# A change to a kernel

A Trainium2 kernel in Tile for eight cores. Each change is traced through the code before it is run; then its result is given, and at the end why.

## The inputs

From the reference program:

~~~python
kernel_name = 'mk_flamingo_gated_d1_seqx_r2_74310a'
~~~

The reference program's inputs, by name, type and shape, before any split over the cores:

~~~text
x: bfloat16 [16, 512, 512]
ctx_1024: bfloat16 [16, 512, 512]
g_xattn: bfloat16 [1]
g_ffn: bfloat16 [1]
L0_ffn_w1: bfloat16 [2048, 512]
L0_ffn_b1: bfloat16 [2048]
L0_ffn_w2: bfloat16 [512, 2048]
L0_ffn_b2: bfloat16 [512]
~~~

## The kernel

This version passes the check below.

~~~python
import concourse.bass as bass
import concourse.tile as tile
from concourse import mybir
from concourse.libnrt import PhysicalAddress, get_dma_mask_from_physical, logical_to_physical_core_id
from concourse.masks import make_identity
F32 = mybir.dt.float32
BF = mybir.dt.bfloat16
F16 = mybir.dt.float16
U16 = mybir.dt.uint16
ALU = mybir.AluOpType
ACTF = mybir.ActivationFunctionType
GROUP8 = [list(range(8))]
SC = 2.0**116
FLOOR = 2.0**-6
EDGE = 16.0 * 1.0325
NT = 8
L_LO, L_HI = 1e-20, 1e20
def input_shard_spec():
    ax = ("core_a", "core_b", "hbm")
    return {
        "L0_ffn_w1": (ax, None),
        "L0_ffn_w2": (None, ax),
    }
def kernel(tc: tile.TileContext, ins: dict, outs: list) -> None:
    nc = tc.nc
    x_d, c_d = ins["x"], ins["ctx_1024"]
    w1_d, b1_d, w2_d, b2_d = ins["L0_ffn_w1"], ins["L0_ffn_b1"], ins["L0_ffn_w2"], ins["L0_ffn_b2"]
    out_d = outs[0]
    from contextlib import ExitStack
    with ExitStack() as st:
        cp = st.enter_context(tc.sbuf_pool(name="const", bufs=1))
        wk = st.enter_context(tc.sbuf_pool(name="work", bufs=2))
        ps = st.enter_context(tc.psum_pool(name="ps", bufs=1))
        xb = cp.tile([128, NT, 512], BF, name="xb")
        cb = cp.tile([128, NT, 512], BF, name="cb")
        w1n = cp.tile([128, 2, 512], BF, name="w1n")
        w2n = cp.tile([128, 4, 256], BF, name="w2n")
        gn = cp.tile([128, 2], BF, name="gn")
        b1n = cp.tile([16, 128], BF, name="b1n")
        b2n = cp.tile([128, 512], BF, name="b2n")
        pida = nc.scalar.partition_id()
        xa = x_d[bass.ds(pida * 2, 1)].rearrange("b (i p) d -> p (b i) d", p=128)
        ca = c_d[bass.ds(pida * 2, 1)].rearrange("b (i p) d -> p (b i) d", p=128)
        nc.sync.dma_start(out=w1n[:], in_=w1_d.rearrange("(h p) d -> p h d", p=128))
        nc.scalar.dma_start(out=xb[:, 0:1], in_=xa[:, 0:1])
        nc.scalar.dma_start(out=cb[:, 0:2], in_=ca[:, 0:2])
        nc.scalar.dma_start(out=xb[:, 1:2], in_=xa[:, 1:2])
        pid = nc.sync.partition_id()
        xv = x_d[bass.ds(pid * 2, 2)].rearrange("b (i p) d -> p (b i) d", p=128)
        cv = c_d[bass.ds(pid * 2, 2)].rearrange("b (i p) d -> p (b i) d", p=128)
        nc.sync.dma_start(out=gn[:, 0:1], in_=ins["g_xattn"][:].partition_broadcast(128))
        nc.sync.dma_start(out=gn[:, 1:2], in_=ins["g_ffn"][:].partition_broadcast(128))
        nc.sync.dma_start(out=cb[:, 2:3], in_=cv[:, 2:3])
        nc.sync.dma_start(out=w2n[:], in_=w2_d.rearrange("(c p) h -> p c h", p=128))
        nc.sync.dma_start(out=xb[:, 2:4], in_=xv[:, 2:4])
        nc.sync.dma_start(out=b1n[:], in_=b1_d.rearrange("(c p) -> c p", p=128))
        nc.sync.dma_start(out=cb[:, 3:5], in_=cv[:, 3:5])
        nc.sync.dma_start(out=b2n[:], in_=b2_d[:].partition_broadcast(128))
        nc.sync.dma_start(out=xb[:, 4:8], in_=xv[:, 4:8])
        nc.sync.dma_start(out=cb[:, 5:8], in_=cv[:, 5:8])
        w2m = cp.tile([128, 2, 512], BF, name="w2m")
        nc.vector.memset(w2m[:, 0], 1.0)
        mhalf = cp.tile([128, 1], F32, name="mhalf")
        nc.gpsimd.memset(mhalf[:], -0.5)
        ident = cp.tile([128, 128], BF, name="ident")
        make_identity(nc, ident[:])
        tri = cp.tile([128, 4, 128], BF, name="tri")
        nc.vector.memset(tri[:], 1.0)
        nc.gpsimd.affine_select(out=tri[:], in_=tri[:], compare_op=ALU.is_ge, fill=0.0, base=0,
                                pattern=[[0, 4], [1, 128]], channel_multiplier=-1)
        tg = cp.tile([128, 2], F32, name="tg")
        warm = cp.tile([128, 1], F32, name="warm")
        nc.scalar.activation(warm[:], mhalf[:], ACTF.Tanh)
        bq = cp.tile([128, 512], F16, name="bq")
        vv = cp.tile([128, NT, 16, 33], BF, name="vv")
        nc.vector.memset(vv[:, :, :, 32:33], 1.0)
        w1m = cp.tile([128, 4, 256], BF, name="w1m")
        w1a = cp.tile([128, 8, 4, 256], BF, name="w1a")
        w2a = cp.tile([128, 8, 2, 512], BF, name="w2a")
        b1s = cp.tile([128, 16], F32, name="b1s")
        w2t = cp.tile([128, 2, 512], BF, name="w2t")
        w2s = cp.tile([128, 1024], BF, name="w2s")
        w2g = cp.tile([128, 1024], BF, name="w2g")
        qT = cp.tile([128, 4, NT * 128], BF, name="qT")
        kT = cp.tile([128, 4, NT * 128], BF, name="kT")
        rv = [cp.tile([128, 7, 514 if t == 6 else 512], BF, name=f"rv{t}") for t in range(NT)]
        nc.vector.memset(rv[6][:, :, 512:514], 1.0)
        ob6 = cp.tile([128, 514], BF, name="ob6")
        ov = out_d.rearrange("(r b) (i p) d -> b i p r d", b=2, p=128)
        scale = 1.0 / 32.0**0.5
        V, G, A, P = nc.vector, nc.gpsimd, nc.scalar, nc.tensor
        rcs = cp.tile([128, NT, 16], F32, name="rcs")
        def keys(t):
            lo, hi = (t // 4) * 4, (t // 4) * 4 + 3
            return [j for j in (t - 1, t, t + 1) if lo <= j <= hi]
        live, done = {}, set()
        def once(f):
            def g(*a):
                k = (f.__name__,) + tuple(v for v in a if isinstance(v, int) or v in ("q", "f"))
                if k not in done:
                    done.add(k)
                    f(*a)
            return g
        def tp(src, tag="tp", bufs=1):
            t = ps.tile([128, 4, 128], BF, name=tag, bufs=bufs)
            for k, s in enumerate(src):
                P.transpose(t[:, k], s, ident[:])
            return t
        def cols(a):
            return [a[:, k * 128:(k + 1) * 128] for k in range(4)]
        @once
        def ln_stats(tag, t, src):
            s6 = wk.tile([128, 6], F32, name="s6" + tag)
            mv = wk.tile([128, 2], F32, name="mv" + tag)
            V.bn_stats(s6[:], src)
            V.bn_aggr(mv[:], s6[:])
            live["mv" + tag, t] = mv
        @once
        def ln_rstd(tag, t):
            rs = wk.tile([128, 1], F32, name="rs" + tag)
            G.tensor_scalar(rs[:], live["mv" + tag, t][:, 1:2], 1e-5, None, op0=ALU.add)
            G.tensor_tensor(rs[:], rs[:], mhalf[:], op=ALU.pow)
            live["rs" + tag, t] = rs
        @once
        def ln_apply(tag, t, src, eng=V):
            xh = wk.tile([128, 512], BF, name="xh" + tag)
            mv, rs = live.pop(("mv" + tag, t)), live.pop(("rs" + tag, t))
            eng.tensor_scalar(xh[:], src, mv[:, 0:1], rs[:], op0=ALU.subtract, op1=ALU.mult)
            live["xh" + tag, t] = xh
        @once
        def S(t, kc):
            js = keys(t)
            n = len(js)
            s = ps.tile([128, 4, 512], F32, name="s", bufs=1)
            for jj, j in enumerate(js):
                for hh in range(4):
                    P.matmul(s[:, hh, jj * 128:(jj + 1) * 128],
                             lhsT=kT[32 * hh:32 * hh + 32, kc, j * 128:(j + 1) * 128],
                             rhs=qT[32 * hh:32 * hh + 32, kc, t * 128:(t + 1) * 128],
                             start=True, stop=True, tile_position=(32 * hh, 0))
            p = wk.tile([128, 4, 3, 128], BF, name="p", bufs=4)
            live["p", t, kc] = p[:]
            A.activation(p[:, :, 0:n], s[:].rearrange("p h (j q) -> p h j q", j=4)[:, :, 0:n], ACTF.Exp, scale=scale)
        def S2(t, kc):
            js = keys(t)
            s = ps.tile([128, 4, 512], F32, name="s", bufs=1)
            for u in range(2):
                for jj, j in enumerate(js):
                    for hh in range(4):
                        c0 = (2 * u + jj) * 128
                        P.matmul(s[:, hh, c0:c0 + 128],
                                 lhsT=kT[32 * hh:32 * hh + 32, kc + u, j * 128:(j + 1) * 128],
                                 rhs=qT[32 * hh:32 * hh + 32, kc + u, t * 128:(t + 1) * 128],
                                 start=True, stop=True, tile_position=(32 * hh, 0))
            p = wk.tile([128, 4, 4, 128], BF, name="pp", bufs=2)
            live["p", t, kc], live["p", t, kc + 1] = p[:, :, 0:2], p[:, :, 2:4]
            A.activation(p[:].rearrange("p h j q -> p h (j q)"), s[:], ACTF.Exp, scale=scale)
        @once
        def mask(t, kc, part=2):
            js = keys(t)
            n = len(js)
            p = live["p", t, kc]
            if js[0] < t and part != 1:
                G.affine_select(out=p[:, :, 0], in_=p[:, :, 0], compare_op=ALU.is_ge, fill=0.0, base=0,
                                pattern=[[0, 4], [-1, 128]], channel_multiplier=1)
            if js[-1] > t and part != 0:
                G.affine_select(out=p[:, :, n - 1], in_=p[:, :, n - 1], compare_op=ALU.is_ge, fill=0.0, base=0,
                                pattern=[[0, 4], [1, 128]], channel_multiplier=-1)
        @once
        def AV(t, kc, tag="tp", bufs=1):
            js = keys(t)
            n = len(js)
            p = live.pop(("p", t, kc))
            av = ps.tile([128, 4, 33], F32, name=tag, bufs=bufs)
            for hh in range(4):
                for jj, j in enumerate(js):
                    P.matmul(av[:, hh], lhsT=p[:, hh, jj], rhs=vv[:, j, kc * 4 + hh], start=jj == 0, stop=jj == n - 1)
            live["av", t, kc] = av
        @once
        def rcp(t, kc):
            V.reciprocal(rcs[:, t, kc * 4:kc * 4 + 4], live["av", t, kc][:, :, 32])
        @once
        def evac(t, kc):
            if kc == 0:
                live["at", t] = wk.tile([128, 512], F32, name="att")
            V.scalar_tensor_tensor(live["at", t][:, kc * 128:(kc + 1) * 128].rearrange("p (h e) -> p h e", h=4),
                                   live.pop(("av", t, kc))[:, :, 0:32], tg[:, 0:1],
                                   rcs[:, t, kc * 4:kc * 4 + 4].unsqueeze(2).broadcast_to([128, 4, 32]),
                                   op0=ALU.mult, op1=ALU.mult)
        @once
        def resA(t, eng=G):
            x1 = live["x1", t] = wk.tile([128, 512], F32, name="x1", bufs=4)
            eng.tensor_tensor(x1[:, 0:384], live["at", t][:, 0:384], xb[:, t, 0:384], op=ALU.add)
        @once
        def resB(t):
            V.tensor_tensor(live["x1", t][:, 384:512], live.pop(("at", t))[:, 384:512], xb[:, t, 384:512], op=ALU.add)
        @once
        def F1(t, pc):
            hb = wk.tile([128, 4, 128], BF, name="hb", bufs=3)
            f = ps.tile([128, 4, 128], F32, name="f1", bufs=2)
            xT = live["xT", t]
            for c in range(4):
                hc = pc * 4 + c
                for k in range(4):
                    P.matmul(f[:, c], lhsT=w1a[:, hc // 2, k, (hc % 2) * 128:(hc % 2) * 128 + 128], rhs=xT[:, k],
                             start=k == 0, stop=k == 3)
            for c in range(4):
                A.activation(hb[:, c], f[:, c], ACTF.Relu, bias=b1s[:, pc * 4 + c:pc * 4 + c + 1], scale=SC)
            live["hb", t, pc] = hb
        @once
        def Q(t, pc, n):
            if pc == 0 and n == 0:
                live["hq", t] = wk.tile([128, 16, 128], BF, name="hq")
            b = live["hb", t, pc][:].rearrange("p a b -> p (a b)")
            q = live["hq", t][:, pc * 4:pc * 4 + 4].rearrange("p a b -> p (a b)")
            if n == 0:
                live["hg", t, pc] = wk.tile([128, 512], BF, name="hg")
            g = live["hg", t, pc][:]
            if n == 0:
                V.tensor_scalar(g, b, SC * FLOOR, EDGE, op0=ALU.max, op1=ALU.mult)
            elif n == 1:
                V.tensor_scalar(g.bitcast(U16), g.bitcast(U16), 0x7F80, 0x0040, op0=ALU.bitwise_and, op1=ALU.bitwise_or)
            elif n == 2:
                V.tensor_tensor(q, b, g, op=ALU.add)
            else:
                V.tensor_tensor(q, q, g, op=ALU.subtract)
                del live["hb", t, pc], live["hg", t, pc]
        @once
        def F2(t, pc):
            if pc == 0:
                live["f2", t] = ps.tile([128, 512], F32, name="f2", bufs=1)
            for hc in range(pc * 4, pc * 4 + 4):
                P.matmul(live["f2", t][:], lhsT=live["hq", t][:, hc], rhs=w2a[:, hc // 2, hc % 2],
                         start=hc == 0, stop=hc == 15)
        @once
        def o16(t):
            o = wk.tile([128, 512], F16, name="o16")
            V.tensor_tensor(o[:], live.pop(("f2", t))[:], bq[:], op=ALU.add)
            live["o", t] = o
        @once
        def fin(t, eng):
            ob = ob6 if t == 6 else wk.tile([128, 512], BF, name="ob", bufs=4)
            eng.scalar_tensor_tensor(ob[:, 0:512], live.pop(("o", t))[:], tg[:, 1:2], live.pop(("x1", t))[:],
                                     op0=ALU.mult, op1=ALU.add)
            live["ob", t] = ob
        def send(cc, t):
            xfer(cc, t, live.pop(("ob", t))[:], rv[t][:], 2 + t, slice(0, 512))
        def xfer(cc, t, src, dst_all, n_sem, sl):
            sem = cc.sems[n_sem]
            for arm in tc.SwitchCoreId([mybir.EngineType.Pool], n=256):
                rank = arm.logical % 8
                base = arm.logical - rank
                phys = [logical_to_physical_core_id(base + r, arm.node_id_4) % 128 for r in range(8)]
                me = int(arm) % 128
                if rank:
                    dst = PhysicalAddress.from_phys(phys[0], node_id=arm.node_id_4)
                    cc.remote_dma(dst_all[:, rank - 1], src, remote_sem=sem, pid=dst.pnc,
                                  routing_id=dst.rid, dma_engine_mask=get_dma_mask_from_physical(me, phys[0]))
                else:
                    n = sum(bin(get_dma_mask_from_physical(p, me)).count("1") for p in phys[1:])
                    cc.wait_inc(sem, n, acquire=[dst_all])
            b, i = t // 4, t % 4
            nc.sync.dma_start(out=ov[b, i, :, 0, sl], in_=src[:, 0:sl.stop - sl.start])
            nc.sync.dma_start(out=ov[b, i, :, 1:8, sl], in_=dst_all[:, :, 0:sl.stop - sl.start], cond=pid < 1, cond_hint=False)
        w2f = w2t[:].rearrange("p a b -> p (a b)")
        w2q = [
            lambda: V.tensor_scalar(w2s[:], w2f, SC, None, op0=ALU.mult),
            lambda: V.tensor_scalar(w2g[:].bitcast(U16), w2f.bitcast(U16), 0x7FFF, None, op0=ALU.bitwise_and),
            lambda: V.tensor_scalar(w2g[:], w2g[:], FLOOR, SC * EDGE, op0=ALU.max, op1=ALU.mult),
            lambda: V.tensor_scalar(w2g[:].bitcast(U16), w2g[:].bitcast(U16), 0x7F80, 0x0040,
                                    op0=ALU.bitwise_and, op1=ALU.bitwise_or),
            lambda: V.tensor_tensor(w2s[:], w2s[:], w2g[:], op=ALU.add),
            lambda: V.tensor_tensor(w2s[:], w2s[:], w2g[:], op=ALU.subtract),
            lambda: V.tensor_scalar(w2m[:].rearrange("p a b -> p (a b)"), w2s[:], 1.0 / SC, 1.0 / SC,
                                    op0=ALU.mult, op1=ALU.mult),
        ]
        def kcopy(t, p, eng):
            if eng is A:
                A.activation(kT[:, :, t * 128:(t + 1) * 128], p[:], ACTF.Copy)
            else:
                V.tensor_copy(kT[:, :, t * 128:(t + 1) * 128], p[:])
        def busy(n, tag="f1", bufs=2):
            t = ps.tile([128, 512], F32, name=tag, bufs=bufs)
            for _ in range(n):
                P.matmul(t[:], lhsT=w2m[:, 0, 0:128], rhs=w2m[:, 0], start=True, stop=True)
        @once
        def ktp(t, tag="tp", bufs=1):
            live["ktp", t] = tp(cols(cb[:, t]), tag, bufs)
        @once
        def kcp(t, eng):
            kcopy(t, live.pop(("ktp", t)), eng)
        @once
        def qtp(t, tag="tp", bufs=1):
            live["qtp", t] = tp(cols(live.pop(("xhq", t))[:]), tag, bufs)
        @once
        def qcp(t):
            V.tensor_copy(qT[:, :, t * 128:(t + 1) * 128], live.pop(("qtp", t))[:])
        @once
        def xtp(t, tag="tp", bufs=1):
            live["xtp", t] = tp(cols(live.pop(("xhf", t))[:]), tag, bufs)
        @once
        def xcp(t):
            live["xT", t] = wk.tile([128, 4, 128], BF, name="xT")
            V.tensor_copy(live["xT", t][:], live.pop(("xtp", t))[:])
        @once
        def vcopy(t, eng=V):
            eng.tensor_copy(vv[:, t, :, 0:32], cb[:, t].rearrange("p (h e) -> p h e", h=16))
        ET = mybir.EngineType
        with tc.collective(replica_groups=GROUP8, shared_outs=[w1a[:], w2a[:]] + [r[:] for r in rv], sems=3 + NT) as cc, \
                tc.manual_schedule(engines={ET.PE, ET.Activation, ET.DVE, ET.Pool}):
            busy(4, "f2", 1)
            pw = [tp(cols(w1n[:, h]), "f1", 2) for h in range(2)]
            busy(2, "f2", 1)
            ln_stats("q", 0, xb[:, 0])
            ln_rstd("q", 0)
            V.tensor_copy(w1m[:, :, 0:128], pw[0][:])
            A.activation(w1m[:, :, 128:256], pw[1][:], ACTF.Copy)
            n1 = cc.remote_dma_broadcast_einops(w1a[:].rearrange("p r k f -> p r (k f)"),
                                                w1m[:].rearrange("p k f -> p (k f)"),
                                                remote_sem=cc.sems[0], repeat="R p f -> S p R f")
            ktp(0, "f2")
            ktp(1, "f1", 2)
            kcp(0, A)
            ln_apply("q", 0, xb[:, 0])
            kcp(1, V)
            A.activation(tg[:], gn[:], ACTF.Tanh)
            vcopy(0, G)
            vcopy(1, G)
            busy(1)
            qtp(0)
            qcp(0)
            S2(0, 0)
            ln_stats("q", 1, xb[:, 1])
            ln_rstd("q", 1)
            vcopy(2, G)
            pw = [tp([w2n[:, k, h * 128:(h + 1) * 128] for k in range(4)], "f1", 2) for h in range(2)]
            b1p = ps.tile([128, 16], BF, name="f1", bufs=2)
            P.transpose(b1p[:], b1n[:], ident[0:16, 0:16])
            for h in range(2):
                V.tensor_copy(w2t[:, h].rearrange("p (k c) -> p k c", k=4), pw[h][:])
            V.tensor_scalar(b1s[:], b1p[:], SC, None, op0=ALU.mult)
            ln_apply("q", 1, xb[:, 1])
            mask(0, 0)
            mask(0, 1)
            busy(4, "f2", 1)
            S2(0, 2)
            w2q[0]()
            w2q[1]()
            w2q[2]()
            qtp(1, "f2")
            qcp(1)
            ktp(2, "f1", 2)
            kcp(2, V)
            AV(0, 0)
            AV(0, 1, "f2")
            rcp(0, 0)
            rcp(0, 1)
            evac(0, 0)
            evac(0, 1)
            mask(0, 2)
            pl = live["p", 0, 3][:, :, 1]
            V.tensor_tensor(pl, pl, tri[:], op=ALU.mult)
            x10 = wk.tile([128, 512], F32, name="x1", bufs=4)
            s60 = wk.tile([128, 2, 6], F32, name="s60", bufs=1)
            live["x1", 0] = x10
            def res_half(h):
                sl = slice(h * 256, h * 256 + 256)
                V.tensor_tensor(x10[:, sl], live["at", 0][:, sl], xb[:, 0, sl], op=ALU.add)
                V.bn_stats(s60[:, h], x10[:, sl])
            res_half(0)
            busy(2)
            S(1, 0)
            AV(0, 2, "f1", 2)
            AV(0, 3, "f1", 2)
            mask(1, 0)
            rcp(0, 2)
            rcp(0, 3)
            evac(0, 2)
            evac(0, 3)
            res_half(1)
            mv = wk.tile([128, 2], F32, name="mvf")
            V.bn_aggr(mv[:], s60[:].rearrange("p a b -> p (a b)"))
            live["mvf", 0] = mv
            done.add(("ln_stats", "f", 0))
            ln_rstd("f", 0)
            busy(2, "f2", 1)
            S(1, 1)
            ktp(3, "f2")
            AV(1, 0)
            ln_stats("q", 2, xb[:, 2])
            w2q[3]()
            rcp(1, 0)
            evac(1, 0)
            S(1, 2)
            kcp(3, A)
            ln_apply("f", 0, live["x1", 0][:])
            mask(1, 1, 0)
            ln_rstd("q", 2)
            mask(1, 1, 1)
            w2q[4]()
            busy(4)
            xtp(0, "f1", 2)
            xcp(0)
            S(1, 3)
            mask(1, 2)
            ln_apply("q", 2, xb[:, 2])
            w2q[5]()
            cc.wait_inc(cc.sems[0], n1, acquire=[w1a[:]])
            F1(0, 0)
            qtp(2)
            w2q[6]()
            qcp(2)
            vcopy(3, G)
            n2 = cc.remote_dma_broadcast_einops(w2a[:].rearrange("p r k f -> p r (k f)"),
                                                w2m[:].rearrange("p k f -> p (k f)"),
                                                remote_sem=cc.sems[1], repeat="R p f -> S p R f")
            AV(1, 1, "f2")
            mask(1, 3)
            F1(0, 1)
            rcp(1, 1)
            evac(1, 1)
            S(2, 0)
            AV(1, 2)
            rcp(1, 2)
            evac(1, 2)
            AV(1, 3, "f2")
            resA(1)
            rcp(1, 3)
            evac(1, 3)
            mask(2, 0)
            F1(0, 2)
            S(2, 1)
            Q(0, 0, 0)
            resB(1)
            Q(0, 0, 1)
            ln_stats("f", 1, live["x1", 1][:])
            ln_rstd("f", 1)
            Q(0, 0, 2)
            Q(0, 0, 3)
            F1(0, 3)
            AV(2, 0)
            ln_stats("q", 3, xb[:, 3])
            mask(2, 1)
            ln_rstd("q", 3)
            ln_apply("f", 1, live["x1", 1][:])
            S(2, 2)
            xtp(1, "f2")
            rcp(2, 0)
            evac(2, 0)
            xcp(1)
            Q(0, 1, 0)
            Q(0, 1, 1)
            Q(0, 1, 2)
            Q(0, 1, 3)
            AV(2, 1)
            mask(2, 2)
            F1(1, 0)
            ln_apply("q", 3, xb[:, 3])
            S(2, 3)
            cc.wait_inc(cc.sems[1], n2, acquire=[w2a[:]])
            F2(0, 0)
            rcp(2, 1)
            evac(2, 1)
            Q(0, 2, 0)
            Q(0, 2, 1)
            qtp(3)
            qcp(3)
            Q(0, 2, 2)
            V.tensor_copy(bq[:], b2n[:])
            Q(0, 2, 3)
            vcopy(4, G)
            F2(0, 1)
            ktp(4)
            kcp(4, V)
            ln_stats("q", 4, xb[:, 4])
            ln_rstd("q", 4)
            for t in range(1, NT):
                a, c, d, e, p = t + 1, t + 2, t + 3, t + 4, t - 1
                def ok(u):
                    return 0 <= u < NT
                for pc in range(4):
                    F1(t, pc)
                    sq = (a, 3) if pc == 0 else (c, pc - 1)
                    if ok(sq[0]):
                        S(*sq)
                    pv = (a, pc + 1) if pc < 3 else (c, 0)
                    has = ("av",) + pv in live
                    if has:
                        rcp(*pv)
                    if pc == 0:
                        if has:
                            evac(*pv)
                        Q(p, 3, 0)
                        Q(p, 3, 1)
                        if ok(d):
                            ln_apply("q", d, xb[:, d])
                        Q(p, 3, 2)
                        Q(p, 3, 3)
                        if 1 < t < NT - 1:
                            fin(t - 2, V)
                    if pc == 1:
                        if has:
                            evac(*pv)
                            resA(a)
                        if ok(d):
                            qtp(d)
                        Q(t, 0, 0)
                        Q(t, 0, 1)
                        if ok(d):
                            qcp(d)
                        if t == NT - 1:
                            o16(p)
                        Q(t, 0, 2)
                        if t == NT - 1:
                            fin(p, V)
                            send(cc, p)
                        Q(t, 0, 3)
                    if pc == 2:
                        if has:
                            evac(*pv)
                            resB(a)
                        o16(p)
                        if ok(e):
                            ktp(e)
                        if ok(a):
                            ln_stats("f", a, live["x1", a][:])
                            ln_rstd("f", a)
                        if ok(e):
                            kcp(e, V)
                        Q(t, 1, 0)
                        Q(t, 1, 1)
                        Q(t, 1, 2)
                        Q(t, 1, 3)
                        if ok(a):
                            ln_apply("f", a, live["x1", a][:])
                    if pc == 3:
                        if has:
                            evac(*pv)
                        if ok(a):
                            xtp(a)
                        if t < NT - 1:
                            Q(t, 2, 0)
                            Q(t, 2, 1)
                        if ok(a):
                            xcp(a)
                        if t < NT - 1:
                            Q(t, 2, 2)
                            if t == NT - 2:
                                fin(p, V)
                                send(cc, p)
                            Q(t, 2, 3)
                        if ok(e):
                            ln_stats("q", e, xb[:, e])
                            ln_rstd("q", e)
                    if ok(sq[0]):
                        mask(*sq)
                    if pc == 2 and ok(e):
                        vcopy(e, G)
                    if t == NT - 1 and pc == 0:
                        F2(p, 2)
                        F2(p, 3)
                    if pc < 2:
                        F2(p, pc + 2)
                    elif t < NT - 1:
                        F2(t, pc - 2)
                    nx = (a, pc + 2) if pc < 2 else (c, pc - 2)
                    if ("p",) + nx in live:
                        AV(*nx)
                    if pc == 1 and 1 < t < NT - 1:
                        send(cc, t - 2)
                    if pc == 2 and t == 6:
                        rf = rcs[:].rearrange("p a b -> p (a b)")
                        ok1 = wk.tile([128, 128], BF, name="ok1", bufs=1)
                        ok2 = wk.tile([128, 128], BF, name="ok2", bufs=1)
                        G.tensor_scalar(ok1[:], rf, 1.0 / L_HI, None, op0=ALU.is_ge)
                        G.tensor_scalar(ok2[:], rf, 1.0 / L_LO, None, op0=ALU.is_le)
                        G.tensor_tensor(ok1[:], ok1[:], ok2[:], op=ALU.mult)
                    if pc == 3 and t == 6:
                        okm = wk.tile([128, 1], F32, name="okm", bufs=1)
                        V.tensor_reduce(okm[:], ok1[:], axis=mybir.AxisListType.X, op=ALU.min)
                        V.tensor_copy(ob6[:, 512:514], okm[:].broadcast_to([128, 2]))
            x1, hq = live.pop(("x1", 7)), live["hq", 7]
            acc = [ps.tile([128, 256], F32, name="f1", bufs=2) for _ in range(2)]
            ob = [wk.tile([128, 256], BF, name=f"obh{h}", bufs=1) for h in range(2)]
            def F2h(h, lo, hi):
                for hc in range(lo, hi):
                    P.matmul(acc[h][:], lhsT=hq[:, hc], rhs=w2a[:, hc // 2, hc % 2, h * 256:(h + 1) * 256],
                             start=hc == 0, stop=hc == 15)
            def out_half(h):
                o = wk.tile([128, 256], F16, name="oh", bufs=2)
                V.tensor_tensor(o[:], acc[h][:], bq[:, h * 256:(h + 1) * 256], op=ALU.add)
                V.scalar_tensor_tensor(ob[h][:], o[:], tg[:, 1:2], x1[:, h * 256:(h + 1) * 256], op0=ALU.mult, op1=ALU.add)
            F2h(0, 0, 8)
            F2h(1, 0, 8)
            for pc in (2, 3):
                for n in range(4):
                    Q(7, pc, n)
            F2h(0, 8, 12)
            F2h(1, 8, 12)
            F2h(0, 12, 16)
            out_half(0)
            F2h(1, 12, 16)
            xfer(cc, 7, ob[0][:], rv[7][:, :, 0:256], 2 + NT - 1, slice(0, 256))
            out_half(1)
            xfer(cc, 7, ob[1][:], rv[7][:, :, 256:512], 2 + NT, slice(256, 512))
            one = cp.tile([128, 1], BF, name="one")
            V.memset(one[:], 1.0)
            okp = ps.tile([1, 8], F32, name="tp", bufs=1)
            P.matmul(okp[:, 0:7], lhsT=one[:], rhs=rv[6][:, :, 512], start=True, stop=True)
            P.matmul(okp[:, 7:8], lhsT=one[:], rhs=ob6[:, 512:513], start=True, stop=True)
            oks = cp.tile([1, 1], F32, name="oks")
            bad = cp.tile([1, 1], mybir.dt.int32, name="bad")
            V.tensor_reduce(oks[:], okp[:], axis=mybir.AxisListType.X, op=ALU.add)
            V.tensor_scalar(bad[:], oks[:], 1023.5, None, op0=ALU.is_lt)
        redo = nc.values_load(bad[:, :], min_val=0, max_val=1)
        with tc.If(redo > 0):
            def area(t, dt):
                return rv[t][:].rearrange("p a b -> p (a b)")[:, 0:3072].bitcast(dt)
            neg = 1e9 * 32.0**0.5
            m01 = area(0, F32)[:, 0:384].rearrange("p (j k) -> p j k", j=3)
            mng = area(0, F32)[:, 384:768].rearrange("p (j k) -> p j k", j=3)
            sm = area(1, F32).rearrange("p (h k) -> p h k", h=4)
            pT = area(2, BF)[:, 0:1536].rearrange("p (h j q) -> p h j q", h=4, j=3)
            pq = area(3, BF)[:, 0:1536].rearrange("p (h k) -> p h k", h=4)
            G.memset(m01, 1.0)
            G.affine_select(out=m01[:, 0], in_=m01[:, 0], compare_op=ALU.is_ge, fill=0.0, base=0,
                            pattern=[[1, 128]], channel_multiplier=-1)
            G.affine_select(out=m01[:, 2], in_=m01[:, 2], compare_op=ALU.is_ge, fill=0.0, base=0,
                            pattern=[[-1, 128]], channel_multiplier=1)
            V.tensor_scalar(mng, m01, -1.0, neg, op0=ALU.add, op1=ALU.mult)
            def attend(t):
                js = keys(t)
                n = len(js)
                j0 = js[0] - t + 1
                for kc in range(4):
                    s = ps.tile([128, 4, 512], F32, name="s", bufs=1)
                    for hh in range(4):
                        P.matmul(s[:, hh, 0:n * 128], lhsT=qT[32 * hh:32 * hh + 32, kc, t * 128:(t + 1) * 128],
                                 rhs=kT[32 * hh:32 * hh + 32, kc, js[0] * 128:(js[-1] + 1) * 128],
                                 start=True, stop=True, tile_position=(32 * hh, 0))
                    mx = wk.tile([128, 4], F32, name="mx", bufs=1)
                    for hh in range(4):
                        w = sm[:, hh, 0:n * 128]
                        V.tensor_tensor(w.rearrange("p (j k) -> p j k", j=n),
                                        s[:, hh, 0:n * 128].rearrange("p (j k) -> p j k", j=n),
                                        m01[:, j0:j0 + n], op=ALU.mult)
                        V.tensor_tensor(w.rearrange("p (j k) -> p j k", j=n), w.rearrange("p (j k) -> p j k", j=n),
                                        mng[:, j0:j0 + n], op=ALU.add)
                    V.tensor_reduce(mx[:], sm[:, :, 0:n * 128], axis=mybir.AxisListType.X, op=ALU.max)
                    V.tensor_scalar(mx[:], mx[:], -scale, None, op0=ALU.mult)
                    for hh in range(4):
                        A.activation(pq[:, hh, 0:n * 128], sm[:, hh, 0:n * 128], ACTF.Exp, bias=mx[:, hh:hh + 1],
                                     scale=scale)
                    for hh in range(4):
                        x = tp([pq[:, hh, jj * 128:(jj + 1) * 128] for jj in range(n)])
                        V.tensor_copy(pT[:, hh, 0:n], x[:, 0:n])
                    av = ps.tile([128, 4, 33], F32, name="tp", bufs=1)
                    for hh in range(4):
                        for jj, j in enumerate(js):
                            P.matmul(av[:, hh], lhsT=pT[:, hh, jj], rhs=vv[:, j, kc * 4 + hh], start=jj == 0, stop=jj == n - 1)
                    live["av", t, kc] = av
                    rcp(t, kc)
                    evac(t, kc)
            with tc.For_i(0, 16) as b:
                done.clear()
                live.clear()
                nc.sync.dma_start(out=xb[:, 0:4], in_=x_d[bass.ds(b, 1)].rearrange("b (i p) d -> p (b i) d", p=128))
                nc.sync.dma_start(out=cb[:, 0:4], in_=c_d[bass.ds(b, 1)].rearrange("b (i p) d -> p (b i) d", p=128))
                for t in range(4):
                    ktp(t)
                    kcp(t, V)
                    vcopy(t)
                    ln_stats("q", t, xb[:, t])
                    ln_rstd("q", t)
                    ln_apply("q", t, xb[:, t])
                    qtp(t)
                    qcp(t)
                for t in range(4):
                    attend(t)
                    resA(t)
                    resB(t)
                    ln_stats("f", t, live["x1", t][:])
                    ln_rstd("f", t)
                    ln_apply("f", t, live["x1", t][:])
                    xtp(t)
                    xcp(t)
                    for pc in range(4):
                        F1(t, pc)
                        for n in range(4):
                            Q(t, pc, n)
                        F2(t, pc)
                    o16(t)
                    fin(t, V)
                    nc.sync.dma_start(out=out_d[bass.ds(b, 1), t * 128:(t + 1) * 128].rearrange("b p d -> p (b d)"),
                                      in_=live.pop(("ob", t))[:])
~~~

## The check

Each version is built for the chip and then run in the instruction-level simulator with its race detector on. The run must end, and the outputs must be finite and agree with the reference within bounds. A version can fail by a data race, a semaphore race, a deadlock, NaN or inf, wrong values, a read of memory that it has not written, or a refusal by the build. The simulator fills memory that was never written with NaN and refuses most reads of bytes that still belong to an earlier tile. Tile gives a tile its slot at its first write; tiles of one tag take their slots in the order in which the code first writes them, while other ready work may be reordered; a deadlock over slots is found when the kernel is built. The race detector takes semaphore waits and drains, with what follows from them, as order. Queue order serves between TensorE's matmuls and transposes, except in the row-tile case below; on another engine it does not order a compute instruction's write after an earlier compute instruction's read, whatever the distance. It also counts as data races, when nothing orders them, two engines on one PSUM bank and 32-partition quadrant, reads included; two matmuls from different row tiles of one tiling mode into one bank and quadrant; and two Pool instructions in which different Q7 cores both read or both write the same 16 partitions, the cores being counted from each operand's start partition. A wait on an engine's compute instruction covers its earlier compute instructions. Most reads of SBUF or PSUM bytes last written under another tensor's name are refused, padding included.

## Change 1, to the kernel above

~~~diff
--- before.py
+++ after.py
@@ -481,33 +481,48 @@
                 for pc in range(4):
                     F1(t, pc)
                     sq = (a, 3) if pc == 0 else (c, pc - 1)
+                    av = (a, pc + 2) if pc < 2 else (c, pc - 2)
+                    def second():
+                        if t == NT - 1 and pc == 0:
+                            F2(p, 2)
+                            F2(p, 3)
+                        if pc < 2:
+                            F2(p, pc + 2)
+                        elif t < NT - 1:
+                            F2(t, pc - 2)
+                        if ok(av[0]):
+                            AV(*av)
+                    def drain():
+                        if ok(av[0]):
+                            rcp(*av)
+                            evac(*av)
                     if ok(sq[0]):
                         S(*sq)
-                    pv = (a, pc + 1) if pc < 3 else (c, 0)
-                    has = ("av",) + pv in live
-                    if has:
-                        rcp(*pv)
+                        mask(*sq)
                     if pc == 0:
-                        if has:
-                            evac(*pv)
                         Q(p, 3, 0)
                         Q(p, 3, 1)
+                        if t < NT - 1:
+                            second()
                         if ok(d):
                             ln_apply("q", d, xb[:, d])
                         Q(p, 3, 2)
                         Q(p, 3, 3)
+                        if t == NT - 1:
+                            second()
+                        drain()
+                        if ok(a):
+                            resA(a)
                         if 1 < t < NT - 1:
                             fin(t - 2, V)
                     if pc == 1:
-                        if has:
-                            evac(*pv)
-                            resA(a)
                         if ok(d):
                             qtp(d)
+                        second()
                         Q(t, 0, 0)
-                        Q(t, 0, 1)
                         if ok(d):
                             qcp(d)
+                        Q(t, 0, 1)
                         if t == NT - 1:
                             o16(p)
                         Q(t, 0, 2)
@@ -515,57 +530,43 @@
                             fin(p, V)
                             send(cc, p)
                         Q(t, 0, 3)
+                        drain()
+                        if ok(a):
+                            resB(a)
                     if pc == 2:
-                        if has:
-                            evac(*pv)
-                            resB(a)
-                        o16(p)
                         if ok(e):
                             ktp(e)
+                        o16(p)
                         if ok(a):
                             ln_stats("f", a, live["x1", a][:])
                             ln_rstd("f", a)
                         if ok(e):
                             kcp(e, V)
+                            vcopy(e, G)
+                        second()
                         Q(t, 1, 0)
                         Q(t, 1, 1)
-                        Q(t, 1, 2)
-                        Q(t, 1, 3)
                         if ok(a):
                             ln_apply("f", a, live["x1", a][:])
+                        Q(t, 1, 2)
+                        drain()
+                        Q(t, 1, 3)
                     if pc == 3:
-                        if has:
-                            evac(*pv)
                         if ok(a):
                             xtp(a)
+                            xcp(a)
+                        second()
                         if t < NT - 1:
-                            Q(t, 2, 0)
-                            Q(t, 2, 1)
-                        if ok(a):
-                            xcp(a)
-                        if t < NT - 1:
-                            Q(t, 2, 2)
+                            for n in range(3):
+                                Q(t, 2, n)
                             if t == NT - 2:
                                 fin(p, V)
                                 send(cc, p)
                             Q(t, 2, 3)
+                        drain()
                         if ok(e):
                             ln_stats("q", e, xb[:, e])
                             ln_rstd("q", e)
-                    if ok(sq[0]):
-                        mask(*sq)
-                    if pc == 2 and ok(e):
-                        vcopy(e, G)
-                    if t == NT - 1 and pc == 0:
-                        F2(p, 2)
-                        F2(p, 3)
-                    if pc < 2:
-                        F2(p, pc + 2)
-                    elif t < NT - 1:
-                        F2(t, pc - 2)
-                    nx = (a, pc + 2) if pc < 2 else (c, pc - 2)
-                    if ("p",) + nx in live:
-                        AV(*nx)
                     if pc == 1 and 1 < t < NT - 1:
                         send(cc, t - 2)
                     if pc == 2 and t == 6:
~~~

### Trace

1. The hunks in order.
 - Hunk 1, top: adds `av = (a, pc + 2) if pc < 2 else (c, pc - 2)`, `second()` (F2 then AV; PSUM tags f2, tp) and `drain()` (rcp, evac; rcs, att). Deletes `pv`/`has`. `mask(*sq)` moves to just after `S(*sq)`.
 - pc 0: `second()` sits after Q(p,3,1), or after Q(p,3,3) at t=7; then `drain()` and `resA(a)` (x1, bufs=4), before `fin(t - 2, V)`.
 - pc 1: `qtp(d)`, `second()`, Q(t,0,0), `qcp(d)`; later `drain()` and `resB(a)`.
 - pc 2: ktp before o16; vcopy after kcp; `second()` before Q(t,1,0); ln_apply before Q(t,1,2); `drain()` before Q(t,1,3).
 - pc 3: xtp, xcp, `second()`, the Q calls, `drain()`, q statistics.
 - Bottom: the old mask, vcopy, F2 and AV block is deleted. No semaphore, shape, pool tag or bufs value changes.

2. Python names. Are `second` and `drain` bound to stale loop variables? Both are called within the trip that defines them, so `t`, `pc`, `p` and `av` hold that trip's values. `AV` and `attend` have their own local `av`. `has` has no remaining use. Closed.

3. Does every AV have its scores?
 - t=1, pc0: av=(2,2); S(2,2), mask(2,2) and S(2,3) precede the loop. `S` for (2,3) is skipped by `once`, and mask(2,3) runs now.
 - pc1: av=(2,3), masked at pc0; S(3,0) and mask(3,0) are emitted.
 - pc2: av=(3,0), S(3,1). pc3: av=(3,1), S(3,2).
 - Middle, t=4: (5,2), (5,3), (6,0), (6,1), with scores from t=3 pc3, then t=4 pc0, pc1 and pc2.
 - t=5: (6,2), (6,3), (7,0), (7,1). t=6: (7,2), (7,3), then c=8 fails `ok`. t=7: none.
 Each pair appears once and `live.pop(("p", t, kc))` always finds its key. kT, qT and vv keep their lead: S(4,0) at t=2 needs qT 4 (t=1 pc1) and kT 5 (t=1 pc2), and AV(4,0) needs vv 5 (t=1 pc2).

4. Are F2's operands written before it in program order? F2(p,2) at pc0 reads Q(p,2), finished at pc3 of t-1, or before the loop for p=0. F2(p,3) at pc1 reads Q(p,3), finished at pc0. F2(t,0) at pc2 reads Q(t,0) from pc1. F2(t,1) at pc3 reads Q(t,1) from pc2. At t=7 pc0, `second()` issues F2(6,2) and F2(6,3), and the special case puts it after Q(6,3,3); the later call with pc+2 is skipped by `once`. o16(6) at pc1 follows F2(6,3). No unwritten hq is read.

5. Tag f2 has one slot. F2(t,0) at pc2 starts a new f2 tile, so it needs o16(p) to have read the old one. `o16(p)` precedes `second()`, and its own wait is for F2(p,3) on the PE at pc1. Closed by the order `o16(p)` ... `second()`.

6. Tag tp has one slot. First writes per trip: AV(a,2), qtp(d), AV(a,3), ktp(e), AV(c,0), xtp(a), AV(c,1). Readers: drain at pc0, qcp, drain at pc1, kcp, drain at pc2, xcp, drain at pc3. All but one pair have the reader emitted before the next writer. The exception is pc1: `qtp(d)` then `second()` writes an AV tile, while `qcp(d)` comes after it in code. Is that a slot cycle?
 The PE order is F1(t,1), S, qtp, F2(p,3), AV. The DVE order is Q(t,0,0), qcp, Q(t,0,1) and on to drain. AV waits for qcp. qcp waits for qtp, earlier on the PE, and for Q(t,0,0), which waits for the Relu of F1(t,0). F2(p,3), ahead of AV, waits for Q(p,3,3), which is earlier on DVE. Nothing before qcp on DVE waits for AV(a,3), so there is no cycle among engines.

7. Can the builder place a writer whose slot is released by a later-coded reader? The unchanged prologue has that form: two `pw` tiles fill both f1 slots, then `P.transpose(b1p[:], ...)` writes a third f1 tile before `V.tensor_copy(w2t...)` reads `pw[0]`. The release depends on accessors, and DVE can advance while the PE stalls. The step 6 graph is acyclic in the same way, so the slot is obtainable.

8. x1, four slots, and resA is earlier. At t=2 pc0 x1(3) is the fourth tile beside 0, 1 and 2. At t=3, x1(4) needs tile 0, released by fin(0) at t=2 pc0. At t=6, x1(7) needs x1(3), released by fin(3) at t=5. resA(a) precedes fin(t-2) in the same trip but needs only fin(t-3). Four slots suffice exactly.
 Are the 384 columns written? att(a) columns 0:384 come from evac kc 0, 1 and 2: pc2 and pc3 of the trip before, then pc0. For a=2, kc 0 and 1 precede the loop. resB follows evac(a,3) at pc1. Closed.

9. Other rotating tiles. att(c) starts at pc2 after resB popped att(a); two slots hold. The p tag has at most two outstanding tiles when S writes, of four. hb(t,3) needs hb(t,0), last read at pc1 by Q(t,0,2). xT(a) at pc3 needs xT(t-1), whose F1 readers are finished. xhq goes from ln_apply at pc0 to qtp at pc1; xhf from pc2 to xtp at pc3.

10. Pool order. Moving mask up makes ln_rstd f wait behind mask(c,1), which waits for an Exp after F1(t,2) and S on the PE. Those depend on f1, s, hb and p slots released by earlier Relu, Exp, Q and AV work, not by the delayed ln_apply f(a). At pc0, resA waits on DVE's evac(a,2), then AV(a,2), then mask(a,2), which lies earlier on Pool. No cycle. The pc1 `send(cc, t - 2)` still follows mask, and its ob comes from fin at pc0. Its semaphores are indexed as before.

11. Is there a PSUM or SBUF race? S row tiles still write separate banks through `s[:, hh]` (512 fp32 is one 2 KiB bank per hh). The Trainium skill's PSUM page says any two engines on one bank and quadrant collide; tp tiles pass through the release in step 6, and reads of av follow its matmuls by a tracked dependency. evac takes only one PSUM tensor, as that page requires of VectorE. rcs is read for ok1 at t=6 pc2, after rcp(7,3) now at t=6 pc1, so all 128 columns are written.

12. Weighing. The riskiest new access is AV(a,3) writing tp ahead of the coded `qcp(d)`; it closes because DVE reaches `qcp(d)` with only `Q(t, 0, 0)` before it in pc1. Next is x1's exact fit, closed by `fin(t - 2, V)` one trip earlier. The arithmetic is unchanged. No fault was found, so the forecast is a pass, with residual doubt over slot handling at the build.

Verdict before the run: it passes the check (chance of passing: 88 in 100).

### Result

The version passed the check.

## Why change 1 passed

A near version read memory that it had not written, or went out of bounds:

~~~text
concourse.bass_interp.WorkerFailure: Worker process crashed during simulation: 2 (exit code 1), 3 (exit code 1), 4 (exit code 1), 5 (exit code 1), 6 (exit code 1), 7 (exit code 1), 8 (exit code 1)
Worker 2 raised RuntimeError: Attempt to read data for sbuf tensor hq_3285 (id: 219) accessed memory that's potentially conflicting with
- hq_2263 (line 213, id: 176)
(The other workers' errors are in this exception's `raised`, and on stderr.)
~~~

From that version to this one:

~~~diff
--- before.py
+++ after.py
@@ -503,9 +503,12 @@
                         Q(p, 3, 0)
                         Q(p, 3, 1)
-                        second()
+                        if t < NT - 1:
+                            second()
                         if ok(d):
                             ln_apply("q", d, xb[:, d])
                         Q(p, 3, 2)
                         Q(p, 3, 3)
+                        if t == NT - 1:
+                            second()
                         drain()
                         if ok(a):
~~~

The change could most easily have broken at the last trip, pc 0. There `second()` issues `F2(p, 2)` and also `F2(p, 3)` with p = 6, and `F2(6, 3)` multiplies by `live["hq", t][:, hc]` for hc 12 to 15. Those columns receive their values from `Q(p, 3, 2)` and `Q(p, 3, 3)`: step 2 is the first write of `q`, step 3 subtracts in place.

The line that keeps it right is `if t == NT - 1:` before the later `second()`, placed after `Q(p, 3, 3)`; the earlier call is limited to `t < NT - 1`. On the other trips the only F2 call that `second()` makes at pc 0 is `F2(p, 2)`, whose columns 8 to 11 were finished in the previous trip, or before the loop for p = 0.

The near version called `second()` after `Q(p, 3, 1)` on every trip, so at t = 7 the matmuls read columns 12 to 15 of `hq` before any write to them. With two slots, the tile takes the place of an older `hq`, and those bytes still belong to it. The message says exactly this: a read of `hq_3285` conflicts with `hq_2263`. The check's rule decides: most reads of bytes last written under another tile's name are refused, and this matmul's read is one of them. That the pair is t = 6 over t = 4 is likely, from the slot count.

On a chip. No chip run of this version is shown, and a pass in the simulator leaves that open.

The trace in hindsight. The forecast was right. Step 4 decided it: "the special case puts it after Q(6,3,3)", the very line the near version lacks. Step 12 ranked tp and x1 as riskiest, while the near failure was in step 4's place. Step 9's bound, "The p tag has at most two outstanding tiles when S writes, of four", holds on a recount: at t = 2 pc 0, before `S(3, 3)`, the scores of (3,0) and (3,1) are used, leaving (3,2); at t = 1 pc 0, (2,2) and (2,3) are outstanding; at t = 1 pc 2, before `S(3, 1)`, (3,0) only. The pass settles the doubt over the tp and x1 slots at the build.

To carry over. When a consumer call is hoisted into a producer's sequence inside a loop, check the trip where a special case makes it consume a later block: here the last trip's `F2(p, 3)` must follow `Q(p, 3, 3)`.
